# A change to a kernel

A Trainium2 kernel in raw Bass. Each change is traced through the code before it is run; then its result is given, and at the end why.

## The inputs

From the reference program:

~~~python
kernel_name = 'mk_conv_attn_hybrid_d2_conv_nchw128_r2_8d187c'
~~~

The reference program's inputs, by name, type and shape:

~~~text
x: float32 [4, 64, 32, 32]
L0_conv_gamma: float32 [64]
L0_conv_beta: float32 [64]
L0_conv_W_in: float32 [256, 64]
L0_conv_conv_w: float32 [128, 1, 4]
L0_conv_conv_b: float32 [128]
L0_conv_W_x: float32 [36, 128]
L0_conv_W_dt: float32 [128, 4]
L0_conv_b_dt: float32 [128]
L0_conv_A_log: float32 [128, 16]
L0_conv_D_skip: float32 [128]
L0_conv_W_out: float32 [64, 128]
L0_conv_W_p: float32 [64, 64]
L0_conv_b_p: float32 [64]
L0_conv_s1: float32 [1]
L0_conv_s2: float32 [1]
L1_attn_Wq: float32 [64, 64]
L1_attn_Wk: float32 [64, 64]
L1_attn_Wv: float32 [64, 64]
L1_ffn_ffn_w1: float32 [33, 19, 64, 256]
L1_ffn_ffn_b1: float32 [33, 19, 256]
L1_ffn_ffn_w2: float32 [33, 19, 256, 64]
L1_ffn_ffn_b2: float32 [33, 19, 64]
L1_ffn_wq: float32 [33, 19, 64, 64]
L1_ffn_wk: float32 [33, 19, 64, 64]
L1_ffn_wv: float32 [33, 19, 64, 64]
L1_ffn_wo: float32 [33, 19, 64, 64]
L1_ffn_attn_mask: bool [33, 19]
L1_ffn_ffn_mask: bool [33, 19]
~~~

## The kernel

This version passes the check below. Parts that the changes do not touch are left out, as marked.

~~~python
import concourse.bass as bass
from concourse import mybir
from contextlib import ExitStack
FP32 = mybir.dt.float32
BF16 = mybir.dt.bfloat16
I32 = mybir.dt.int32
U32 = mybir.dt.uint32
U8 = mybir.dt.uint8
ALU = mybir.AluOpType
ACT = mybir.ActivationFunctionType
AX = mybir.AxisListType
B, C, L = 4, 64, 1024
DI, NS, DR = 128, 16, 4
# ... lines 14 to 20 left out
SCALE = float(C) ** -0.5
IDN, PAIR, CEN, MEAN, CAUS, SELV, IOTA = 0, 128, 256, 384, 512, 640, 672
CONSTW = IOTA + 72
MASKW = -(-NSTEP * NOPS // 4)
def atleast(eng, sem, value):
    if not isinstance(value, int) or value > 0:
        eng.wait_ge(sem, value)
def settle(eng, sem, value, passed):
    eng.wait_ge(sem, value)
    eng.sem_inc(passed, 1)
def build_prepare(nc, w, inp):
    ctx = ExitStack()
    with ctx:
        def sb(name, shape, dt=FP32):
            return ctx.enter_context(nc.sbuf_tensor(name, shape, dt))
        def sem(name):
            return ctx.enter_context(nc.semaphore(name))
        xx = sb("xx", [128, B * L])
        win = sb("win", [128, 2, C])
        conv_w = sb("conv_w", [128, 4])
        nat = sb("nat", [128, 11, 128])
        NCA, NCB, NG, NBC, NDT, NO, NP, NQ, NK, NV, NX = range(11)
        wdtT = sb("wdtT", [128, 128])
        a_log = sb("a_log", [128, NS])
        stats = sb("stats", [128, B, 2, 6])
        mv = sb("mv", [128, B, 2])
        gstat = sb("gstat", [128, 2, B])
        gdev = sb("gdev", [128, B])
        grs = sb("grs", [128, B])
        z0 = [sb(f"z0_{i}", [128, L]) for i in range(2)]
        sq = [sb(f"sq_{i}", [128, L]) for i in range(2)]
        zt = [sb(f"zt_{b}", [128, L]) for b in range(B)]
        sd = [sb(f"sd_{b}", [128, L]) for b in range(B)]
        pw = [ctx.enter_context(nc.psum_tensor(f"pw{i}", [128, HALF], FP32)) for i in range(2)]
        pg = pw[0]
# ... lines 56 to 62 stand in the diff
        z0_done, dev_done, sq_done, var_done = sem("z0_done"), sem("dev_done"), sem("sq_done"), sem("var_done")
        sd_done, rs_done, zt_done, dve_x, act_x = sem("sd_done"), sem("rs_done"), sem("zt_done"), sem("dve_x"), sem("act_x")
        sel_done, code_chain = sem("sel_done"), sem("code_chain")
        mask_words = sb("mask_words", [1, 2, MASKW], I32)
        mask_bytes = mask_words[:, :, :].bitcast(U8)
        flags = sb("flags", [1, 2, NSTEP * NOPS])
        cst = w["cst"]
        block = ctx.enter_context(nc.Block())
        @block.sync
        def _(sp):
            xd = inp["x"].rearrange("b c h w -> c b (h w)")
            sp.dma_start(xx[0:C, :].rearrange("c (b t) -> c b t", b=B), xd).then_inc(x_in, 16)
            xg = inp["x"].rearrange("b (g j) h w -> j g b (h w)", j=8)
            for j in range(8):
                sp.dma_start(xx[C + 8 * j:C + 8 * j + 8, :].rearrange("g (b t) -> g b t", b=B),
                             xg[j, :, :, :]).then_inc(x_in, 16)
            sp.dma_start(win[:, :, :], inp["W_in"].rearrange("(j d) c -> d j c", j=2)).then_inc(w_in, 16)
            sp.dma_start(conv_w[:, :], inp["conv_w"].rearrange("d a k -> d (a k)")).then_inc(w_in, 16)
            for half in range(2):
                sp.dma_start(w["gam"][C * half:C * half + C, :], inp["gamma"].rearrange("(c a) -> c a", a=1)).then_inc(w_in, 16)
                sp.dma_start(w["bet"][C * half:C * half + C, :], inp["beta"].rearrange("(c a) -> c a", a=1)).then_inc(w_in, 16)
            for r in range(2):
                sp.dma_start(w["xst"][C * r:C * r + C, :].rearrange("c (p t) -> c p t", p=2),
                             inp["x"].rearrange("(p r) c h w -> r c p (h w)", r=2)[r, :, :, :]).then_inc(xst_in, 16)
            sp.wait_ge(xst_in, 32)
        @block.gpsimd
        def _(pool):
            nc.gpsimd.memset(nat[:, :, :], 0.0).then_inc(zeroed, 1)
# ... lines 91 to 100 stand in the diff
            pool.wait_ge(code_chain, 3)
            nc.gpsimd.tensor_tensor(flags[:, 0, :], flags[:, 0, :], flags[:, 1, :], ALU.add).then_inc(code_chain, 1)
            pool.wait_ge(code_chain, 4)
            nc.gpsimd.tensor_scalar(flags[:, 1, :], flags[:, 0, :], 0.0, 1000.0, ALU.is_equal, ALU.mult).then_inc(code_chain, 1)
            pool.wait_ge(code_chain, 5)
            nc.gpsimd.tensor_tensor(flags[:, 0, :], flags[:, 0, :], flags[:, 1, :], ALU.add).then_inc(code_chain, 1)
            pool.wait_ge(code_chain, 6)
            nc.gpsimd.tensor_tensor(w["code"][:, 0:n].rearrange("a (b o) -> a b o", o=NOPS),
                                    flags[:, 0, :].rearrange("a (b o) -> a b o", o=NOPS),
                                    cst[0:1, IOTA:IOTA + NSTEP].unsqueeze(2).broadcast_to((1, NSTEP, NOPS)), ALU.add).then_inc(code_chain, 1)
        @block.scalar
        def _(act):
            act.dma_start(cst[:, :], inp["consts"]).then_inc(cst_in, 16)
            act.wait_ge(zeroed, 1)
            for j, row in ((0, 0), (2, 64), (3, 96), (1, 32)):
                act.dma_start(nat[row:row + 32, NBC, :], inp["W_x"][DR:DR + 32, :]).then_inc(act_w_in, 16)
            act.dma_start(nat[0:DR, NX, :], inp["W_x"][0:DR, :]).then_inc(act_w_in, 16)
            act.dma_start(nat[:, NDT, 0:DR], inp["W_dt"]).then_inc(act_w_in, 16)
            act.dma_start(nat[0:C, NO, :], inp["W_out"]).then_inc(act_w_in, 16)
            act.dma_start(a_log[:, :], inp["A_log"]).then_inc(act_w_in, 16)
# ... lines 121 to 137 stand in the diff
            act.wait_ge(gsd_done, 1)
            nc.scalar.activation(grs[:, :], gdev[:, :], ACT.Exp, scale=-0.5).then_inc(grs_done, 1)
            def square(b):
                act.wait_ge(dev_done, b + 1)
                atleast(act, var_done, b - 1)
                nc.scalar.activation(sq[b % 2][:, :], pd[b % 2][:, :], ACT.Square).then_inc(sq_done, 1)
            def log(b):
                act.wait_ge(var_done, b + 1)
                nc.scalar.activation(sd[b][:, :], pv[:, :], ACT.Ln, bias=w["eps"][:, :]).then_inc(sd_done, 1)
            square(0)
            for b in range(B):
# ... lines 149 to 154 stand in the diff
            act.wait_ge(zeroed, 3)
            for b in range(B):
                if b + 1 < B:
                    nc.scalar.activation(sd[b + 1][:, :], sd[b + 1][:, :], ACT.Exp, scale=-0.5).then_inc(rs_done, 1)
                act.wait_ge(zt_done, b + 1)
                plain, shuffled = b * XW, (B + b) * XW
                nc.scalar.activation(w["xs"][C:128, plain + 4:plain + 4 + L], zt[b][0:C, :], ACT.Identity,
                                     bias=w["bet"][0:C, :], scale=w["gam"][0:C, :])
                nc.scalar.activation(w["xs"][0:C, shuffled + 3:shuffled + 3 + L], zt[b][C:128, :], ACT.Identity,
                                     bias=w["bet"][C:128, :], scale=w["gam"][C:128, :]).then_inc(act_x, 1)
        turns = [(NCA, w["wca"], 1.0), (NCB, w["wcb"], 1.0), (NG, w["wg"], 1.0), (NBC, w["wbc"], 0.5),
                 (NDT, wdtT, 1.0), (NO, w["wo"], 0.25), (NP, w["wp"], 1.0), (NQ, w["wq1"], 1.0),
                 (NK, w["wk1"], 1.0), (NV, w["wv1"], 1.0)]
        @block.vector
        def _(dve):
            dve.wait_ge(cst_in, 16)
            nc.vector.tensor_copy(w["sel"][:, :, :], cst[:, SELV:SELV + 32].unsqueeze(2).broadcast_to((128, 32, 128))).then_inc(sel_done, 1)
            dve.wait_ge(x_in, 16 * 9)
            for b in range(B):
                for h in range(2):
                    nc.vector.bn_stats(stats[:, b, h, :], xx[:, b * L + h * HALF:b * L + (h + 1) * HALF]).then_inc(stats_done, 1)
            dve.wait_ge(stats_done, 2 * B)
            for b in range(B):
                nc.vector.bn_aggr(mv[:, b, :], stats[:, b, :, :].rearrange("p h s -> p (h s)")).then_inc(aggr_done, 1)
            dve.wait_ge(pair_done, 1)
            nc.vector.tensor_copy(gstat[:, :, :], pg[:, 0:2 * B].rearrange("p (b s) -> p s b", s=2)).then_inc(gn_chain, 1)
            dve.wait_ge(gn_chain, 1)
            nc.vector.tensor_tensor(gdev[:, :], mv[:, :, 0], gstat[:, 0, :], ALU.subtract).then_inc(gn_chain, 1)
# ... lines 183 to 187 left out
            def group_normed(b):
                atleast(dve, dev_done, b - 1)
                nc.vector.tensor_scalar(z0[b % 2][:, :], xx[:, b * L:(b + 1) * L], gstat[:, 0, b:b + 1], grs[:, b:b + 1],
                                        ALU.subtract, ALU.mult).then_inc(z0_done, 1)
            def keep(b):
                dve.wait_ge(sq_done, b + 1)
                nc.vector.tensor_copy(zt[b][:, :], pd[b % 2][:, :]).then_inc(dev_out, 1)
# ... lines 195 to 201 left out
            dve.wait_ge(zeroed, 1)
            for slot, lo, hi in ((NCA, 3, 2), (NCB, 1, 0)):
                for part, tap in ((0, lo), (1, hi)):
                    nc.vector.tensor_scalar(nat[:, slot, C * part:C * part + C], win[:, 0, :],
                                            conv_w[:, tap:tap + 1], None, ALU.mult).then_inc(scaled, 1)
            nc.vector.tensor_copy(nat[:, NG, 0:C], win[:, 1, :]).then_inc(scaled, 1)
            def turned_out(n):
                slot, to, by = turns[n]
                dve.wait_ge(turned, n + 1)
                nc.vector.tensor_scalar(to[:, :], pw[n % 2][:, 0:128], by, None, ALU.mult).then_inc(weight_out, 1)
            dve.wait_ge(zeroed, 3)
            for b in range(B):
# ... lines 214 to 216 left out
                dve.wait_ge(dev_out, b + 1)
# ... lines 218 to 220 left out
                nc.vector.tensor_scalar(w["xs"][0:C, plain + 3:plain + 3 + L], zt[b][0:C, :], w["gam"][0:C, :],
                                        w["bet"][0:C, :], ALU.mult, ALU.add).then_inc(dve_x, 1)
                nc.vector.tensor_scalar(w["xs"][C:128, shuffled + 4:shuffled + 4 + L], zt[b][C:128, :], w["gam"][C:128, :],
                                        w["bet"][C:128, :], ALU.mult, ALU.add).then_inc(dve_x, 1)
# ... lines 225 to 228 left out
            dve.wait_ge(a_exp, 1)
            nc.vector.tensor_scalar(w["aneg"][:, :], a_log[:, :], -1.0, None, ALU.mult)
            nc.vector.tensor_scalar(w["hcb"][:, :], w["cb"][:, :], 0.5, None, ALU.mult)
            dve.wait_ge(zeroed, 4)
            for i in range(2):
                nc.vector.tensor_scalar(w["res"][:, i, 0:C], cst[:, IDN:IDN + C], w["scol"][:, i:i + 1], None, ALU.mult)
        @block.tensor
        def _(pe):
            pe.wait_ge(cst_in, 16)
            pe.wait_ge(aggr_done, B)
            nc.tensor.matmul(pg[:, 0:2 * B], cst[:, PAIR:PAIR + 128], mv[:, :, :].rearrange("p b s -> p (b s)"),
                             start=True, stop=True).then_inc(pair_done, 1)
            def deviations(b):
                pe.wait_ge(z0_done, b + 1)
                atleast(pe, dev_out, b - 1)
                atleast(pe, sq_done, b - 1)
                for h in range(2):
                    last = nc.tensor.matmul(pd[b % 2][:, h * HALF:(h + 1) * HALF], cst[:, CEN:CEN + 128],
                                            z0[b % 2][:, h * HALF:(h + 1) * HALF], start=True, stop=True)
                last.then_inc(dev_done, 1)
            def variances(b):
                pe.wait_ge(sq_done, b + 1)
                atleast(pe, sd_done, b)
                for h in range(2):
                    last = nc.tensor.matmul(pv[:, h * HALF:(h + 1) * HALF], cst[:, MEAN:MEAN + 128],
                                            sq[b % 2][:, h * HALF:(h + 1) * HALF], start=True, stop=True)
                last.then_inc(var_done, 1)
            deviations(0)
            for b in range(B):
                if b + 1 < B:
# ... lines 259 to 265 stand in the diff
            pe.wait_ge(weight_out, len(turns))
            nc.tensor.matmul(pw[0][:, 0:128], nat[:, NX, :], wdtT[:, :], start=True, stop=True).then_inc(turned, 1)
def build_scan(nc, w, inp):
    ctx = ExitStack()
    with ctx:
        def sb(name, shape, dt=FP32):
            return ctx.enter_context(nc.sbuf_tensor(name, shape, dt))
        def ps(name, shape):
            return ctx.enter_context(nc.psum_tensor(name, shape, FP32))
        def sem(name):
            return ctx.enter_context(nc.semaphore(name))
        u2 = [sb(f"u2_{i}", [DI, L]) for i in range(2)]
        gate = [sb(f"gate_{i}", [DI, L]) for i in range(2)]
        dt = [sb(f"dt_{i}", [DI, L]) for i in range(2)]
        dtu = [sb(f"dtu_{i}", [DI, L]) for i in range(2)]
        bc3 = [sb(f"bc3_{i}", [128, L], BF16) for i in range(2)]
        yg = [sb(f"yg_{i}", [DI, L]) for i in range(2)]
        da = [sb(f"da_{i}", [DI, L]) for i in range(2)]
        cc = [sb(f"cc_{i}", [DI, L]) for i in range(2)]
        hh = [sb(f"hh_{i}", [DI, L]) for i in range(2)]
        hc = [sb(f"hc_{i}", [DI, L]) for i in range(2)]
        th, xb = sb("th", [DI, L]), sb("xb", [DI, L])
        th2, xb2 = sb("th2", [DI, L]), sb("xb2", [DI, L])
        ex, one = sb("ex", [DI, L]), sb("one", [DI, L])
        ln, rl = sb("ln", [DI, L]), sb("rl", [DI, L])
        rest, yt = sb("rest", [128, L]), sb("yt", [DI, L])
        pb = [ps(f"pb_{i}", [DI, L]) for i in range(2)]
        pc = ps("pc", [DI, HALF])
        px = ps("px", [128, HALF])
        py = ps("py", [DI, L])
        b_full, c_full, c_out = sem("b_full"), sem("c_full"), sem("c_out")
        dbu_done, da_done, scan_done = sem("dbu_done"), sem("da_done"), sem("scan_done")
        hc_done, hc_used, y_free, yg_done = sem("hc_done"), sem("hc_used"), sem("y_free"), sem("yg_done")
        px_full, px_free = sem("px_full"), sem("px_free")
        u_done, g_done, e_done, one_done, lost_done, part_done, l_done, dt_done, dtu_done = (
            sem("u_done"), sem("g_done"), sem("e_done"), sem("one_done"), sem("lost_done"), sem("part_done"),
            sem("l_done"), sem("dt_done"), sem("dtu_done"))
        bc1_done, bc_chain = sem("bc1_done"), sem("bc_chain")
        xm_done, stacked = sem("xm_done"), sem("stacked")
        BC_OPS = 3
        PIECES = 8
        ident, xs = w["cst"][:, IDN:IDN + 128], w["xs"]
        def half(h):
# ... lines 309 to 320 stand in the diff
            atleast(pe, px_free, k - 1 if early else k)
            at = (s * B + b) * XW + h * HALF
            if kind == 0:
                nc.tensor.matmul(px[:, :], w["wca"][:, :], xs[:, bass.ds(at + 3, HALF)], start=True, stop=False)
                last = nc.tensor.matmul(px[:, :], w["wcb"][:, :], xs[:, bass.ds(at + 1, HALF)], start=False, stop=True)
            elif kind == 1:
                last = nc.tensor.matmul(px[:, :], w["wg"][:, :], xs[:, bass.ds(at + 3, HALF)], start=True, stop=True)
            else:
                pe.wait_ge(u_done, 2 * q + h + 1)
                last = nc.tensor.matmul(px[:, :], (w["wdt"] if kind == 2 else w["wbc"])[:, :], u2[par][:, half(h)],
                                        start=True, stop=True)
            last.then_inc(px_full, 1)
        def pe_b(pe, u, n, par, q):
            if n == 0:
                pe.wait_ge(bc_chain, BC_OPS * (q + 1))
            atleast(pe, scan_done, u - 1)
            for h in range(2):
                last = nc.tensor.matmul(pb[n % 2][:, half(h)], w["sel"][:, n, :], bc3[par][:, half(h)], start=True, stop=True)
# ... lines 339 to 344 stand in the diff
                pe.wait_ge(hc_done, u + 1)
            if n == 0:
                atleast(pe, y_free, 2 * q - 1 + h)
            nc.tensor.matmul(py[:, half(h)], ident, hc[n % 2][:, half(h)], start=(n == 0), stop=(n == NS - 1)).then_inc(hc_used, 1)
        def pe_out(pe, b, h, k):
            atleast(pe, px_free, k)
            pe.wait_ge(yg_done, 2 * b + 2)
            for s in range(2):
                nc.tensor.matmul(px[:, :], w["wo"][:, :], yg[s][:, half(h)], start=(s == 0), stop=False)
            for s in range(2):
                last = nc.tensor.matmul(px[:, :], w["res"][:, s, :], xs[:, bass.ds((s * B + b) * XW + 3 + h * HALF, HALF)],
                                        start=False, stop=(s == 1))
            last.then_inc(px_full, 1)
        def pe_units(pe, b, s, first=False, nxt=None, out=None):
            q, par = 2 * b + s, s
            for n in range(NS):
                u = NS * q + n
                m = (n - 2) % NS
                late = not (first and n < 2)
                pe_c(pe, u, n, par, 0)
                if late:
                    pe_sum(pe, u - 2, m, q if n >= 2 else q - 1, 0)
                if n < NS - 1:
                    pe_b(pe, u + 1, n + 1, par, q)
                elif nxt:
                    pe_b(pe, u + 1, 0, nxt[1], q + 1)
                pe_c(pe, u, n, par, 1)
                if late:
                    pe_sum(pe, u - 2, m, q if n >= 2 else q - 1, 1)
                if nxt and 1 <= n <= PIECES:
                    pe_piece(pe, 2 * nxt[0] + nxt[1], *nxt, n - 1)
                if out and n in (11, 12):
                    pe_out(pe, out[0], n - 11, out[1] + n - 11)
        @block.tensor
        def _(pe):
            for piece in range(PIECES):
                pe_piece(pe, 0, 0, 0, 0, piece)
            pe_b(pe, 0, 0, 0, 0)
            pe_units(pe, 0, 0, first=True, nxt=(0, 1, 0))
            with pe.Fori(0, B - 1) as b:
                pe_units(pe, b, 1, nxt=(b + 1, 0, b))
                pe_units(pe, b + 1, 0, nxt=(b + 1, 1, b), out=(b, use(2 * b + 4, 0, b)))
            b = B - 1
            pe_units(pe, b, 1)
            u = NS * NSEQ
            for back in (2, 1):
                for h in range(2):
                    pe_sum(pe, u - back, NS - back, NSEQ - 1, h)
# ... lines 393 to 399 stand in the diff
            if kind == 0:
                atleast(act, u_done, 2 * q + h - 1)
                nc.scalar.activation(th[:, half(h)], px[:, :], ACT.Tanh, bias=w["hcb"][:, :], scale=0.5)
                nc.scalar.activation(xb[:, half(h)], px[:, :], ACT.Identity, bias=w["cb"][:, :]).then_inc(px_free, 1)
            elif kind == 1:
                atleast(act, g_done, 2 * q + h - 1)
                nc.scalar.activation(th2[:, half(h)], px[:, :], ACT.Tanh, scale=0.5)
                nc.scalar.activation(xb2[:, half(h)], px[:, :], ACT.Identity).then_inc(px_free, 1)
            elif kind == 2:
                atleast(act, dt_done, q)
                nc.scalar.activation(ex[:, half(h)], px[:, :], ACT.Abs, bias=w["bdt"][:, :])
                nc.scalar.activation(rl[:, half(h)], px[:, :], ACT.Relu, bias=w["bdt"][:, :]).then_inc(px_free, 1)
# ... lines 412 to 418 stand in the diff
        def act_ln(act, q):
            act.wait_ge(one_done, 2 * q + 2)
            nc.scalar.activation(ln[:, :], one[:, :], ACT.Ln).then_inc(l_done, 1)
        def act_exp(act, u, n, par, q):
            if n == 0:
                act.wait_ge(dt_done, q + 1)
            atleast(act, scan_done, u - 1)
            nc.scalar.activation(da[n % 2][:, :], dt[par][:, :], ACT.Exp, scale=w["aneg"][:, n:n + 1]).then_inc(da_done, 1)
        def act_c(act, u, n, h):
            act.wait_ge(c_full, 2 * u + h + 1)
            if h == 0:
                atleast(act, hc_done, u - 1)
            nc.scalar.activation(cc[n % 2][:, half(h)], pc[:, :], ACT.Copy).then_inc(c_out, 1)
        def act_out(act, b, h, k):
            act.wait_ge(px_full, k + 1)
            nc.scalar.activation(w["xm"][:, bass.ds(b * L + h * HALF, HALF)], px[0:C, :], ACT.Copy).then_inc(px_free, 1)
        def act_units(act, b, s, nxt=None, out=None):
            q, par = 2 * b + s, s
            for n in range(NS):
                u = NS * q + n
                act_c(act, u, n, 0)
                if nxt and 2 <= n <= PIECES + 1:
                    act_piece(act, 2 * nxt[0] + nxt[1], nxt[1], nxt[2], n - 2)
                if out and n in (12, 13):
                    act_out(act, out[0], n - 12, out[1] + n - 12)
                act_c(act, u, n, 1)
                if n < NS - 1:
                    act_exp(act, u + 1, n + 1, par, q)
                elif nxt:
                    act_exp(act, u + 1, 0, nxt[1], q + 1)
                if nxt and n in (6, 7):
                    act_one(act, 2 * nxt[0] + nxt[1], nxt[2], n - 6)
                if nxt and n == 10:
                    act_ln(act, 2 * nxt[0] + nxt[1])
# ... lines 453 to 462 stand in the diff
                act_units(act, b, 1, nxt=(b + 1, 0, b))
                act_units(act, b + 1, 0, nxt=(b + 1, 1, b), out=(b, use(2 * b + 4, 0, b)))
            b = B - 1
            act_units(act, b, 1)
            for h in range(2):
# ... lines 468 to 474 stand in the diff
                dve.wait_ge(px_free, k + 1)
                atleast(dve, yg_done, q - 1)
                nc.vector.scalar_tensor_tensor(u2[par][:, half(h)], th[:, half(h)], 1.0, xb[:, half(h)],
                                               ALU.add, ALU.mult).then_inc(u_done, 1)
            elif kind == 1:
                dve.wait_ge(px_free, k + 1)
                atleast(dve, yg_done, q - 1)
                nc.vector.scalar_tensor_tensor(gate[par][:, half(h)], th2[:, half(h)], 1.0, xb2[:, half(h)],
                                               ALU.add, ALU.mult).then_inc(g_done, 1)
            elif kind == 3:
                dve.wait_ge(bc1_done, 2 * q + h + 1)
                if h == 0:
                    atleast(dve, bc_chain, BC_OPS * q)
                nc.vector.tensor_tensor(rest[64:128, half(h)], px[64:128, :], bc3[par][64:128, half(h)],
                                        ALU.subtract).then_inc(px_free, 1)
        def dve_lost(dve, q):
# ... lines 491 to 497 stand in the diff
            nc.vector.tensor_tensor(rest[96:128, :], rest[96:128, :], bc3[par][96:128, :], ALU.subtract).then_inc(bc_chain, 1)
            dve.wait_ge(bc_chain, base + 2)
            nc.vector.tensor_copy(bc3[par][96:128, :], rest[96:128, :]).then_inc(bc_chain, 1)
        def dve_dt(dve, q, par):
            dve.wait_ge(l_done, q + 1)
            dve.wait_ge(part_done, q + 1)
            atleast(dve, da_done, NS * (q - 1))
            nc.vector.tensor_tensor(dt[par][:, :], ln[:, :], rl[:, :], ALU.add).then_inc(dt_done, 1)
        def dve_dtu(dve, q, par):
            dve.wait_ge(dt_done, q + 1)
            atleast(dve, dbu_done, NS * (q - 1))
            nc.vector.tensor_tensor(dtu[par][:, :], dt[par][:, :], u2[par][:, :], ALU.mult).then_inc(dtu_done, 1)
        def dve_unit(dve, u, n, par, q):
            dve.wait_ge(b_full, u + 1)
            if n == 0:
                dve.wait_ge(dtu_done, q + 1)
            nc.vector.tensor_tensor(pb[n % 2][:, :], pb[n % 2][:, :], dtu[par][:, :], ALU.mult).then_inc(dbu_done, 1)
            dve.wait_ge(da_done, u + 1)
            dve.wait_ge(dbu_done, u + 1)
            atleast(dve, hc_done, u - 1)
            nc.vector.tensor_tensor_scan(hh[n % 2][:, :], da[n % 2][:, :], pb[n % 2][:, :], 0.0,
                                         ALU.mult, ALU.add).then_inc(scan_done, 1)
        def dve_y(dve, q, s, h):
            dve.wait_ge(hc_used, 2 * NS * (q + 1) - 1 + h)
            if h == 0:
                atleast(dve, yg_done, q)
            nc.vector.scalar_tensor_tensor(yt[:, half(h)], u2[s][:, half(h)], w["dsk"][:, :], py[:, half(h)],
                                           ALU.mult, ALU.add).then_inc(y_free, 1)
        def dve_units(dve, b, s, nxt=None, prev=None):
            q, par = 2 * b + s, s
            for n in range(NS):
                u = NS * q + n
                if prev and n == 2:
                    for h in range(2):
                        dve_y(dve, q - 1, prev[1], h)
                dve_unit(dve, u, n, par, q)
                if nxt:
                    qn = 2 * nxt[0] + nxt[1]
                    if 3 <= n <= 6:
                        dve_piece(dve, qn, nxt[1], nxt[2], n - 3)
                    if n in (8, 9):
                        dve_piece(dve, qn, nxt[1], nxt[2], n - 2)
                    if n == 8:
                        dve_lost(dve, qn)
                    if n == 10:
                        dve_parts(dve, qn, nxt[1], nxt[2])
                    if n == 12:
                        dve_dt(dve, qn, nxt[1])
                    if n == 13:
# ... lines 547 to 558 stand in the diff
                dve_units(dve, b + 1, 0, nxt=(b + 1, 1, b), prev=(b, 1))
            b = B - 1
            dve_units(dve, b, 1, prev=(b, 0))
            for h in range(2):
                dve_y(dve, NSEQ - 1, 1, h)
        def pool_hc(pool, u, n):
            pool.wait_ge(scan_done, u + 1)
            pool.wait_ge(c_out, 2 * u + 2)
            atleast(pool, hc_used, 2 * (u - 1))
            nc.gpsimd.tensor_tensor(hc[n % 2][:, :], hh[n % 2][:, :], cc[n % 2][:, :], ALU.mult).then_inc(hc_done, 1)
        def pool_dt(pool, q):
            settle(pool, lost_done, q + 1, pool_passed)
            nc.gpsimd.tensor_tensor(rl[:, :], rl[:, :], ex[:, :], ALU.subtract).then_inc(part_done, 1)
        def pool_gate(pool, q, s, b):
            pool.wait_ge(y_free, 2 * q + 2)
            atleast(pool, px_free, use(2 * b + 2, 0, b - 1) + 2 if not isinstance(b, int) or b > 0 else 0)
            nc.gpsimd.tensor_tensor(yg[s][:, :], yt[:, :], gate[s][:, :], ALU.mult).then_inc(yg_done, 1)
        def pool_units(pool, b, s, nxt=None, prev=None):
            q = 2 * b + s
            for n in range(NS):
                pool_hc(pool, NS * q + n, n)
                if prev and n == 2:
                    pool_gate(pool, q - 1, prev[1], prev[0])
                if nxt and n == 8:
                    pool_dt(pool, 2 * nxt[0] + nxt[1])
        @block.gpsimd
        def _(pool):
            pool_dt(pool, 0)
            pool_units(pool, 0, 0, nxt=(0, 1, 0))
# ... lines 588 to 593 left out
        def _(sp):
            sp.wait_ge(xm_done, 1)
            for r in range(2):
                sp.dma_start(w["xm2"][C * r:C * r + C, :].rearrange("c (p t) -> c p t", p=2),
                             w["xm"][:, :].rearrange("c (p r t) -> c r p t", p=2, r=2)[:, r, :, :]).then_inc(stacked, 16)
            sp.wait_ge(stacked, 32)
class Attention:
    GRP = T2C // 128
    def __init__(self, nc, ctx, w, causal):
# ... lines 603 to 613 left out
        self.o2 = sb("o2", [128, 2, C])
# ... lines 615 to 625 left out
    def before(self, eng, sem, k, g, value):
        if not (isinstance(g, int) and g == 0 and (self.causal is False or value <= 0)):
            atleast(eng, sem, value)
# ... lines 629 to 639 left out
    def pe_project(self, pe, k, src, src_wait, wq, wk, wv):
        nc = self.nc
        for c in range(4):
            src_wait(pe, c)
            for m, (wt, out) in enumerate(((wq, self.q_out), (wk, self.k_out))):
                atleast(pe, out, 4 * k + c)
                nc.tensor.matmul(self.pt[m][:, :], wt[:, :], src[:, c * HALF:(c + 1) * HALF],
                                 start=True, stop=True).then_inc(self.qk_full, 1)
        for g in range(self.GRP):
            out = (self.v_out0, self.v_out1)[g % 2]
            atleast(pe, out, 8 * k + g // 2)
            nc.tensor.matmul(self.ob[g % 2][:, 0:128], src[:, g * 128:(g + 1) * 128], wv[:, :],
                             start=True, stop=True).then_inc(self.v_full, 1)
    def act_project(self, act, k):
# ... lines 654 to 658 left out
        for g in range(1, self.GRP, 2):
            act.wait_ge(self.v_full, self.GRP * k + g + 1)
            nc.scalar.activation(self.vv[:, g, :, 0:C], self.ob[1][:, 0:128].rearrange("p (r c) -> p r c", r=2),
                                 ACT.Copy).then_inc(self.v_out1, 1)
    def dve_project(self, dve, k):
# ... lines 664 to 668 left out
        for g in range(0, self.GRP, 2):
            dve.wait_ge(self.v_full, self.GRP * k + g + 1)
            nc.vector.tensor_copy(self.vv[:, g, :, 0:C], self.ob[0][:, 0:128].rearrange("p (r c) -> p r c", r=2)).then_inc(self.v_out0, 1)
# ... lines 672 to 686 left out
    def pe_turn(self, pe, k, g, i, r):
        nc, t, n = self.nc, 2 * (self.GRP * k + g) + r, self.blocks(i)
        pe.wait_ge(self.p_done, t + 1)
        if isinstance(k, int) and isinstance(g, int) and k == 0 and g == 0 and r == 0:
            pe.wait_ge(self.k_out, 4)
        for j in range(min(n, 4)):
            if j == 0:
                atleast(pe, self.pt0_out, t)
# ... lines 695 to 697 left out
        for j in range(4, n):
            if j == 4:
                atleast(pe, self.pt1_out, self.seconds(k, g, i, r))
# ... lines 701 to 715 left out
    def pe_back(self, pe, k, g):
        nc, n = self.nc, self.GRP * k + g
        pe.wait_ge(self.o_out, 2 * n + 2)
        atleast(pe, self.ot_out, n)
# ... lines 720 to 751 left out
    def dve_output(self, dve, k, g, r):
# ... lines 753 to 755 left out
        nc.vector.reciprocal(self.rc[:, r:r + 1], self.ob[r][:, C:C + 1]).then_inc(self.rc_done, 1)
        dve.wait_ge(self.rc_done, t + 1)
        if r == 0:
            atleast(dve, self.ot_full, self.GRP * k + g)
        nc.vector.tensor_scalar(self.o2[:, r, :], self.ob[r][:, 0:C], self.rc[:, r:r + 1], None, ALU.mult).then_inc(self.o_out, 1)
# ... lines 761 to 776 left out
    def act_exp(self, act, k, g, i, r):
# ... lines 778 to 784 left out
        nc.scalar.activation(self.p[r][:, 0:n], self.s[r][:, 0:n], ACT.Exp, bias=self.nm[:, r:r + 1],
# ... lines 786 to 800 left out
    def pool_group(self, pool, k, g):
        nc = self.nc
        for r in range(2):
            t = 2 * (self.GRP * k + g) + r
            self.before(pool, self.s_full, k, g, t - 1)
            if not (isinstance(t, int) and t == 0):
                settle(pool, self.qs_ready, t, self.passed)
            rows = slice(C * r, C * r + C)
# ... lines 809 to 827 left out
    def pe_all(self, pe, k):
        if isinstance(k, int):
# ... lines 830 to 844 left out
def build_attend(nc, w, inp):
    ctx = ExitStack()
    with ctx:
        def sb(name, shape):
            return ctx.enter_context(nc.sbuf_tensor(name, shape, FP32))
        def sem(name):
            return ctx.enter_context(nc.semaphore(name))
# ... lines 852 to 854 left out
        ln_dev, ln_sq, ln_var, ln_sd, ln_rs, ln_z = (sem("ln_dev"), sem("ln_sq"), sem("ln_var"), sem("ln_sd"), sem("ln_rs"), sem("ln_z"))
        zb_done, wp_full, t1_done, t2_done = sem("zb_done"), sem("wp_full"), sem("t1_done"), sem("t2_done")
        NCH = T2C // HALF
        def col(c):
            return slice(c * HALF, (c + 1) * HALF)
# ... lines 860 to 870 left out
        def act_norm(act, call):
# ... lines 872 to 877 left out
            for c in range(NCH):
                act.wait_ge(ln_sd, NCH * call + c + 1)
                nc.scalar.activation(sd[:, col(c)], sd[:, col(c)], ACT.Exp, scale=-0.5).then_inc(ln_rs, 1)
# ... lines 881 to 894 left out
        def _(pe):
            pe_norm(pe, 0, w["xm2"], lambda eng, c: None)
            for c in range(NCH):
                pe.wait_ge(zb_done, c + 1)
                atleast(pe, t1_done, c - 1)
# ... lines 900 to 912 left out
        def _(dve):
# ... lines 914 to 918 left out
            for c in range(NCH):
                dve.wait_ge(wp_full, c + 1)
                nc.vector.scalar_tensor_tensor(t1[:, col(c)], at.pt[c % 2][:, :], w["bp"][:, :], w["xst"][:, col(c)],
# ... lines 922 to 930 left out
def build_experts(nc, w, inp, out):
    ctx = ExitStack()
    with ctx:
        def sb(name, shape, dt=FP32):
            return ctx.enter_context(nc.sbuf_tensor(name, shape, dt))
        def sem(name):
            return ctx.enter_context(nc.semaphore(name))
# ... lines 938 to 947 left out
        zeroed, att_loaded, ffn_loaded = sem("ex_zeroed"), sem("att_loaded"), sem("ffn_loaded")
        row_full, pick, word_done, word_read = sem("row_full"), sem("pick"), sem("word_done"), sem("word_read")
        wo_full, h_att, z1_full, zh_act, zh_dve, z2_full, h_ffn = (
            sem("wo_full"), sem("h_att"), sem("z1_full"), sem("zh_act"), sem("zh_dve"), sem("z2_full"), sem("h_ffn"))
        added, stored, passed = sem("added"), sem("stored"), sem("passed")
# ... lines 953 to 956 left out
        def col(c):
            return slice(c * HALF, (c + 1) * HALF)
# ... lines 959 to 985 left out
        def _(sp):
            def attend(k, e):
                for i, name in enumerate(("wq", "wk", "wv", "wo")):
                    src = inp[name].rearrange("b o i j -> i (b o) j")[:, bass.ds(e, 1), :].rearrange("i a j -> i (a j)")
                    for r in range(2):
                        s = slice(C * r, C * r + C)
                        sp.dma_start(wa[i][s, s], src).then_inc(att_loaded, 16)
            def feed(k, ka, e):
                s1 = inp["ffn_w1"].rearrange("b o i j -> i (b o) j")[:, bass.ds(e, 1), :].rearrange("i a j -> i (a j)")
                s2 = inp["ffn_w2"].rearrange("b o (m i) j -> i (b o) m j", m=2)[:, bass.ds(e, 1), :, :].rearrange("i a m j -> i (a m) j")
                sb1 = inp["ffn_b1"].rearrange("b o (m i) -> i m (b o)", m=2)
                sb2 = inp["ffn_b2"].rearrange("b o i -> i (b o)")[:, bass.ds(e, 1)]
                for r in range(2):
                    s = slice(C * r, C * r + C)
                    sp.dma_start(w1[r][s, :], s1).then_inc(ffn_loaded, 16)
                    sp.dma_start(w2[r][:, :, s], s2).then_inc(ffn_loaded, 16)
# ... lines 1002 to 1004 left out
            sp.wait_ge(zeroed, 8)
            run(sp, attend, feed)
            dst = out.rearrange("(p r) c h w -> r c p (h w)", r=2)
            for c in range(NCH):
                sp.wait_ge(added, c + 1)
                p, a = c // 2, (c % 2) * HALF
                for r in range(2):
                    sp.dma_start(dst[r, :, p, a:a + HALF], yy[C * r:C * r + C, col(c)]).then_inc(stored, 16)
            sp.wait_ge(stored, 2 * NCH * 16)
        @block.gpsimd
        def _(pool):
            for t in wa:
                nc.gpsimd.memset(t[:, :], 0.0).then_inc(zeroed, 1)
            for t in w1:
                nc.gpsimd.memset(t[:, :], 0.0).then_inc(zeroed, 1)
            for t in w2:
                nc.gpsimd.memset(t[:, :, :], 0.0).then_inc(zeroed, 1)
# ... lines 1022 to 1080 left out
        def _(dve):
# ... lines 1082 to 1100 left out
            def select(j, ka, kf, b):
# ... lines 1102 to 1115 left out
                atleast(dve, word_read, 5 * j)
# ... lines 1117 to 1126 left out
INPUTS = {"x": "x", "gamma": "L0_conv_gamma", "beta": "L0_conv_beta", "W_in": "L0_conv_W_in",
          "conv_w": "L0_conv_conv_w", "conv_b": "L0_conv_conv_b", "W_x": "L0_conv_W_x", "W_dt": "L0_conv_W_dt",
          "b_dt": "L0_conv_b_dt", "A_log": "L0_conv_A_log", "D_skip": "L0_conv_D_skip", "W_out": "L0_conv_W_out",
          "W_p": "L0_conv_W_p", "b_p": "L0_conv_b_p", "s1": "L0_conv_s1", "s2": "L0_conv_s2",
          "Wq": "L1_attn_Wq", "Wk": "L1_attn_Wk", "Wv": "L1_attn_Wv",
          "ffn_w1": "L1_ffn_ffn_w1", "ffn_b1": "L1_ffn_ffn_b1", "ffn_w2": "L1_ffn_ffn_w2", "ffn_b2": "L1_ffn_ffn_b2",
          "wq": "L1_ffn_wq", "wk": "L1_ffn_wk", "wv": "L1_ffn_wv", "wo": "L1_ffn_wo",
          "attn_mask": "L1_ffn_attn_mask", "ffn_mask": "L1_ffn_ffn_mask"}
def program(nc, inp, out):
    ctx = ExitStack()
    with ctx:
        shapes = {"cst": [128, CONSTW], "xst": [128, T2C], "gam": [128, 1], "bet": [128, 1], "bp": [128, 1],
                  "eps": [128, 1], "wp": [128, 128], "wq1": [128, 128], "wk1": [128, 128], "wv1": [128, 128],
                  "xm2": [128, T2C], "code": [1, 2 * NSTEP * NOPS + NOPS]}
        scan_only = {"xs": [128, NSEQ * XW], "cb": [128, 1], "hcb": [128, 1], "bdt": [128, 1], "dsk": [128, 1],
                     "scol": [128, 2], "aneg": [128, NS], "wca": [128, 128], "wcb": [128, 128], "wg": [128, 128],
                     "wbc": [128, 128], "wdt": [128, 128], "wo": [128, 128], "res": [128, 2, 128]}
        w = {name: ctx.enter_context(nc.sbuf_tensor("w_" + name, shape, FP32)) for name, shape in shapes.items()}
        with ExitStack() as scans:
# ... lines 1146 to 1148 left out
            build_prepare(nc, w, inp)
            with nc.sbuf_tensor("w_xm", [C, B * L], FP32) as w["xm"]:
                build_scan(nc, w, inp)
        w["t2"] = ctx.enter_context(nc.sbuf_tensor("w_t2", [128, T2C], FP32))
        w["h"] = ctx.enter_context(nc.sbuf_tensor("w_h", [128, T2C], FP32))
        build_attend(nc, w, inp)
        build_experts(nc, w, inp, out)
def constants():
# ... lines 1157 to 1160 left out
    chan = np.concatenate([np.arange(C), C + (np.arange(C) % 8) * 8 + np.arange(C) // 8])
    t[:, PAIR:PAIR + 128] = 0.5 * (chan[:, None] // 2 == chan[None, :] // 2)
    same = (r[:, None] // C == r[None, :] // C)
    t[:, MEAN:MEAN + 128] = same / C
    t[:, CEN:CEN + 128] = np.eye(128) - same / C
# ... lines 1166 to 1170 left out
def kernel(**inputs):
# ... lines 1172 to 1175 left out
    arrays, inp = {}, {}
# ... lines 1177 to 1182 left out
    for name, a in arrays.items():
        inp[name[3:]] = nc.dram_tensor(name, a.shape, mybir.dt.from_np(a.dtype), kind="ExternalInput").ap()
    out = nc.dram_tensor("out", (B, C, 32, 32), FP32, kind="ExternalOutput").ap()
    program(nc, inp, out)
    r = run_bass_kernel_spmd(nc, [arrays], core_ids=[0])
    return r.results[0]["out"]
~~~

## The check

Each version is built for the chip and then run in the instruction-level simulator with its race detector on. The run must end, and the outputs must be finite and agree with the reference within bounds. A version can fail by a data race, a semaphore race, a deadlock, NaN or inf, wrong values, a read of memory that it has not written, or a refusal by the build. The simulator fills memory that was never written with NaN and refuses most reads of bytes that still belong to an earlier tile.

## Change 1, to the kernel above

~~~diff
--- before.py
+++ after.py
@@ -56,7 +56,7 @@
         pd = [ctx.enter_context(nc.psum_tensor(f"pd_{i}", [128, L], FP32)) for i in range(2)]
         pv = ctx.enter_context(nc.psum_tensor("pv", [128, L], FP32))
         zeroed, x_in, w_in, act_w_in = sem("zeroed"), sem("x_in"), sem("w_in"), sem("act_w_in")
-        cst_in, xst_in, dev_out = sem("cst_in"), sem("xst_in"), sem("dev_out")
+        cst_in, xst_in, dev_out, pool_w_in = sem("cst_in"), sem("xst_in"), sem("dev_out"), sem("pool_w_in")
         scaled, turned, weight_out = sem("scaled"), sem("turned"), sem("weight_out")
         a_exp, stats_done, aggr_done, pair_done = sem("a_exp"), sem("stats_done"), sem("aggr_done"), sem("pair_done")
         gn_chain, gsd_done, grs_done = sem("gn_chain"), sem("gsd_done"), sem("grs_done")
@@ -91,10 +91,19 @@
             nc.gpsimd.memset(w["eps"][:, :], EPS).then_inc(zeroed, 1)
             nc.gpsimd.memset(w["xs"][:, :], 0.0).then_inc(zeroed, 1)
             nc.gpsimd.memset(w["res"][:, :, :], 0.0).then_inc(zeroed, 1)
+            for i, name in ((0, "s1"), (1, "s2")):
+                pool.dma_start(w["scol"][:, i:i + 1], inp[name].rearrange("(a c) -> a c", a=1).broadcast_to((128, 1))).then_inc(pool_w_in, 16)
+            pool.dma_start(mask_words[:, 0, :], inp["attn_mask"].rearrange("(a w) -> a w", a=1)).then_inc(pool_w_in, 16)
+            pool.dma_start(mask_words[:, 1, :], inp["ffn_mask"].rearrange("(a w) -> a w", a=1)).then_inc(pool_w_in, 16)
+            for r in range(2):
+                s = slice(C * r, C * r + C)
+                for slot, name in ((NP, "W_p"), (NQ, "Wq"), (NK, "Wk"), (NV, "Wv")):
+                    pool.dma_start(nat[s, slot, s], inp[name]).then_inc(pool_w_in, 16)
+                pool.dma_start(w["bp"][s, :], inp["b_p"].rearrange("(c a) -> c a", a=1)).then_inc(pool_w_in, 16)
             n = NSTEP * NOPS
             nc.gpsimd.memset(w["code"][:, n:], 1000.0).then_inc(code_chain, 1)
             pool.wait_ge(cst_in, 16)
-            pool.wait_ge(act_w_in, 16 * 25)
+            pool.wait_ge(pool_w_in, 16 * 14)
             nc.gpsimd.tensor_copy(flags[:, :, :], mask_bytes[:, :, 0:NSTEP * NOPS]).then_inc(code_chain, 1)
             pool.wait_ge(code_chain, 2)
             nc.gpsimd.tensor_scalar(flags[:, 1, :], flags[:, 1, :], 2.0, None, ALU.mult).then_inc(code_chain, 1)
@@ -121,17 +130,6 @@
             act.dma_start(w["cb"][:, :], inp["conv_b"].rearrange("(d a) -> d a", a=1)).then_inc(act_w_in, 16)
             act.dma_start(w["bdt"][:, :], inp["b_dt"].rearrange("(d a) -> d a", a=1)).then_inc(act_w_in, 16)
             act.dma_start(w["dsk"][:, :], inp["D_skip"].rearrange("(d a) -> d a", a=1)).then_inc(act_w_in, 16)
-            for i, name in ((0, "s1"), (1, "s2")):
-                act.dma_start(w["scol"][:, i:i + 1], inp[name].rearrange("(a c) -> a c", a=1).broadcast_to((128, 1))).then_inc(act_w_in, 16)
-            act.dma_start(mask_words[:, 0, :], inp["attn_mask"].rearrange("(a w) -> a w", a=1)).then_inc(act_w_in, 16)
-            act.dma_start(mask_words[:, 1, :], inp["ffn_mask"].rearrange("(a w) -> a w", a=1)).then_inc(act_w_in, 16)
-            for r in range(2):
-                s = slice(C * r, C * r + C)
-                for slot, name in ((NP, "W_p"), (NQ, "Wq"), (NK, "Wk"), (NV, "Wv")):
-                    act.dma_start(nat[s, slot, s], inp[name]).then_inc(act_w_in, 16)
-                act.dma_start(w["bp"][s, :], inp["b_p"].rearrange("(c a) -> c a", a=1)).then_inc(act_w_in, 16)
-            act.wait_ge(act_w_in, 16 * 25)
-            nc.scalar.activation(a_log[:, :], a_log[:, :], ACT.Exp).then_inc(a_exp, 1)
             act.wait_ge(gn_chain, 4)
             act.wait_ge(zeroed, 2)
             nc.scalar.activation(gdev[:, :], gdev[:, :], ACT.Ln, bias=w["eps"][:, :]).then_inc(gsd_done, 1)
@@ -149,6 +147,8 @@
                 if b + 1 < B:
                     square(b + 1)
                 log(b)
+            act.wait_ge(act_w_in, 16 * 11)
+            nc.scalar.activation(a_log[:, :], a_log[:, :], ACT.Exp).then_inc(a_exp, 1)
             act.wait_ge(sd_done, B)
             nc.scalar.activation(sd[0][:, :], sd[0][:, :], ACT.Exp, scale=-0.5).then_inc(rs_done, 1)
             act.wait_ge(w_in, 16 * 6)
@@ -259,7 +259,8 @@
                     deviations(b + 1)
                 variances(b)
             pe.wait_ge(scaled, 5)
-            pe.wait_ge(act_w_in, 16 * 25)
+            pe.wait_ge(act_w_in, 16 * 11)
+            pe.wait_ge(pool_w_in, 16 * 14)
             for n, (slot, _, _) in enumerate(turns):
                 atleast(pe, weight_out, n - 1)
                 nc.tensor.transpose(pw[n % 2][:, 0:128], nat[:, slot, :], cst[:, IDN:IDN + 128]).then_inc(turned, 1)
@@ -309,12 +310,16 @@
             return slice(h * HALF, (h + 1) * HALF)
         def use(q, piece, out_before):
             return PIECES * q + piece + 2 * out_before
+        def kinds(q):
+            return (0, 2, 3, 1) if isinstance(q, int) and q == 0 else (0, 1, 2, 3)
+        def place(q, kind, h):
+            return 2 * kinds(q).index(kind) + h
         def bank(q, piece):
             return pc if isinstance(q, int) and q == 0 and piece % 2 else px
         block = ctx.enter_context(nc.Block())
         pool_passed = sem("pool_passed")
         def pe_piece(pe, q, b, s, out_before, piece):
-            kind, h, par = piece // 2, piece % 2, s
+            kind, h, par = kinds(q)[piece // 2], piece % 2, s
             k = use(q, piece, out_before)
             early = isinstance(q, int) and q == 0
             px = bank(q, piece)
@@ -339,6 +344,8 @@
             last.then_inc(b_full, 1)
         def pe_c(pe, u, n, par, h):
             atleast(pe, c_out, 2 * u + h)
+            if isinstance(u, int) and u == 0 and h == 0:
+                pe.wait_ge(px_free, PIECES)
             nc.tensor.matmul(pc[:, :], w["sel"][:, NS + n, :], bc3[par][:, half(h)], start=True, stop=True).then_inc(c_full, 1)
         def pe_sum(pe, u, n, q, h):
             if h == 0:
@@ -393,7 +400,7 @@
             for h in range(2):
                 pe_out(pe, b, h, use(NSEQ, 0, b) + h)
         def act_piece(act, q, par, out_before, piece):
-            kind, h = piece // 2, piece % 2
+            kind, h = kinds(q)[piece // 2], piece % 2
             px = bank(q, piece)
             k = use(q, piece, out_before)
             act.wait_ge(px_full, k + 1)
@@ -412,7 +419,7 @@
             else:
                 nc.scalar.activation(bc3[par][:, half(h)], px[:, :], ACT.Copy).then_inc(bc1_done, 1)
         def act_one(act, q, out_before, h):
-            act.wait_ge(px_free, use(q, 4 + h, out_before) + 1)
+            act.wait_ge(px_free, use(q, place(q, 2, h), out_before) + 1)
             nc.scalar.activation(ex[:, half(h)], ex[:, half(h)], ACT.Exp, scale=-1.0).then_inc(e_done, 1)
             act.wait_ge(e_done, 2 * q + h + 1)
             nc.scalar.activation(one[:, half(h)], ex[:, half(h)], ACT.Identity, bias=1.0).then_inc(one_done, 1)
@@ -453,10 +460,11 @@
         @block.scalar
         def _(act):
             for piece in range(PIECES):
+                if piece == 6:
+                    act_ln(act, 0)
                 act_piece(act, 0, 0, 0, piece)
-                if piece in (4, 5):
-                    act_one(act, 0, 0, piece - 4)
-            act_ln(act, 0)
+                if piece in (2, 3):
+                    act_one(act, 0, 0, piece - 2)
             act_exp(act, 0, 0, 0, 0)
             act_units(act, 0, 0, nxt=(0, 1, 0))
             with act.Fori(0, B - 1) as b:
@@ -468,7 +476,7 @@
                 act_out(act, b, h, use(NSEQ, 0, b) + h)
             act.drain().then_inc(xm_done, 1)
         def dve_piece(dve, q, par, out_before, piece):
-            kind, h = piece // 2, piece % 2
+            kind, h = kinds(q)[piece // 2], piece % 2
             px = bank(q, piece)
             k = use(q, piece, out_before)
             if kind == 0:
@@ -491,7 +499,7 @@
             dve.wait_ge(one_done, 2 * q + 2)
             nc.vector.scalar_tensor_tensor(ex[:, :], one[:, :], 1.0, ex[:, :], ALU.subtract, ALU.subtract).then_inc(lost_done, 1)
         def dve_parts(dve, q, par, out_before):
-            dve.wait_ge(px_free, use(q, PIECES - 1, out_before) + 1)
+            dve.wait_ge(px_free, use(q, place(q, 3, 1), out_before) + 1)
             base = BC_OPS * q
             nc.vector.tensor_copy(bc3[par][64:128, :], rest[64:128, :]).then_inc(bc_chain, 1)
             dve.wait_ge(bc_chain, base + 1)
@@ -547,12 +555,15 @@
                         dve_dtu(dve, qn, nxt[1])
         @block.vector
         def _(dve):
-            for piece in range(PIECES):
+            for piece in range(PIECES - 2):
                 dve_piece(dve, 0, 0, 0, piece)
-            dve_lost(dve, 0)
+                if piece == 3:
+                    dve_lost(dve, 0)
             dve_parts(dve, 0, 0, 0)
             dve_dt(dve, 0, 0)
             dve_dtu(dve, 0, 0)
+            for piece in (PIECES - 2, PIECES - 1):
+                dve_piece(dve, 0, 0, 0, piece)
             dve_units(dve, 0, 0, nxt=(0, 1, 0))
             with dve.Fori(0, B - 1) as b:
                 dve_units(dve, b, 1, nxt=(b + 1, 0, b), prev=(b, 0))
~~~

### Trace

1. Hunks in order.
 - A new semaphore `pool_w_in`.
 - Pool now issues the loads of `scol`, `mask_words`, `nat` slots NP/NQ/NK/NV and `bp`, and waits on `pool_w_in`.
 - Those loads leave the scalar queue, along with `act.wait_ge(act_w_in, 16 * 25)` and the early Exp of `a_log`.
 - That Exp returns after the log loop, behind `16 * 11`.
 - PE waits on both load semaphores before the transposes.
 - `kinds` and `place` reorder sequence 0 to (0, 2, 3, 1).
 - `pe_c` waits `px_free` 8 at u = 0.
 - `act_piece`, `act_one`, `dve_piece` and `dve_parts` use the new order.
 - The scalar prologue runs `act_ln` before piece 6 and `act_one` after pieces 2 and 3.
 - The vector prologue runs `dve_lost` after piece 3, and pieces 6 and 7 after `dve_dtu`.

2. Load counts. Pool: 2 for `scol`, 2 for masks, and 2 × (4 + 1) = 10, which makes 14 and matches `16 * 14`. Scalar: 4 for NBC, then NX, NDT, NO and A_log (8), then cb, bdt and dsk, which makes 11 and matches `16 * 11`. Both constants wait for the full total, so each wait covers all its loads.

3. Do the Pool loads into `nat` follow the memset of `nat`? The writer is `nc.gpsimd.memset(nat[:, :, :], 0.0).then_inc(zeroed, 1)`. The next instructions are the memsets of `eps`, `xs` and `res`, then the `scol` and mask loads, then `pool.dma_start(nat[s, slot, s], inp[name])`. No `pool.wait_ge(zeroed, 1)` stands between them. The old place had `act.wait_ge(zeroed, 1)` ahead of its loads, and that wait did not move with them. Issue order on Pool is not completion: the Trainium skill's GPSIMD reference says consecutive Pool instructions are no barrier between the Q7 cores. Its DMA page puts the descriptor generation on a pair of those cores. Nothing on those pages holds the transfer of `W_p` back until cores 2 to 7 have finished zeroing partitions 32 to 127. The bytes of slots NP, NQ, NK and NV then have two unordered writers. Nothing later repairs this, since PE's wait on `pool_w_in` orders only the reader. The three intervening memsets add time but no order.

4. The other Pool targets. `scol`, `bp` and `mask_words` have no printed memset, so no second writer appears. The mask copy waits `pool_w_in` at 224 before reading `mask_bytes`. The scalar loads into `nat` keep their wait on `zeroed`.

5. Readers that relied on the removed 25-load wait. `hcb` reads `cb`, one of the 11 loads behind `a_exp`. `res` reads `scol`, now under `pool_w_in`, which `a_exp` no longer covers. PE waits `pool_w_in` before any transpose, so a vector wait on `turned` would carry it. The calls of `turned_out` lie in left-out lines, so their exact place is unseen. PE's last matmul needs `weight_out` at 10, so they must exist. `bp` is read only in a later block.

6. Moved Exp of `a_log`. Scalar reaches it after `log(3)`. Vector waits for `a_exp` near its end, and squares and logs need nothing from `a_exp` in the printed lines. No cycle forms here.

7. Sequence 0, pieces and banks: 0 and 1 are kind 0, 2 and 3 kind 2, 4 and 5 kind 3, 6 and 7 kind 1. Even pieces use `px`, odd pieces use `pc`. Scalar frees 0 to 3, vector frees 4 and 5 by the subtract, and scalar frees 6 and 7. PE waits `px_free` at k - 1.
 - Piece 2 waits 1 and `u_done` 1; piece 3 waits 2 and `u_done` 2.
 - Piece 4 waits 3; piece 5 waits 4. These thresholds are met by scalar releases in order.
 - Piece 6 waits 5: four scalar releases plus vector piece 4.
 - Piece 7 waits 6.

8. Can the sixth increment be the wrong one? Vector piece 5 reads `pc` and increments after `bc1_done` 2. Scalar piece 6 waits `px_full` 7, which PE piece 6 gives once `px_free` is 5. Its own guard `atleast(act, g_done, 2 * q + h - 1)` is -1 and vanishes, and `act_ln` waits only `one_done` 2. Scalar piece 6 may thus raise `px_free` from 5 to 6 while vector piece 5 still reads `pc`. PE piece 7 then overwrites `pc`. In the old order both vector releases came last, after six scalar releases in order, so the thresholds named one set of increments. Now the wait at 6 can be met by either engine. `dve_parts` waits on 6 too, with the same ambiguity over its own piece 5. This is a second fault: a semaphore race that also permits a PSUM conflict.

9. Remaining prologue waits. `act_one` waits 3 and 4, which equal `place(0, 2, h)` + 1 and are scalar's own releases. `act_ln` needs `one_done` 2, given after piece 3. `dve_lost` needs the same value. Pool's `pool_dt` follows `lost_done`, and `dve_dt` waits `l_done` and `part_done`, both obtainable before pieces 6 and 7. Vector pieces 6 and 7 wait 7 and 8, which scalar supplies once vector pieces 4 and 5 have released, and those come earlier in vector's own order. No deadlock appears. `pe_c` at u = 0 waits 8, so `pc` is free by then.

10. For q = 1 and the loop, `kinds` returns (0, 1, 2, 3) and PE waits on k, so every earlier release is in. The index forms are unchanged there.

11. Ranking. The unordered memset and loads of `nat` stand in the first block, have no wait on any schedule, and are met first. The `px_free` ambiguity comes in the scan block and would surface as a semaphore race if the first fault were not reported. The forecast is a data race on `nat` between Pool's memset and Pool's DMA writes.

Verdict before the run: it fails with a data race (chance of passing: 7 in 100).

### Result

The version failed with a data race.

~~~text
RaceCondition: Single-core race (core 0)
WRITE(nat) without proper synchronization with prior op WRITE(nat) which is Pool instruction #5, but this WRITE is only synchronized with Pool instructions through #4. The current op is SDMA packets on SWDGE queue 0 (qPoolDynamic) engines 0,1,2,3,4,5,6,7,8,9,10,11,12,13,14,15 (#4 on engine 0).
Prior Instruction I-72 :  PL Memset out=[dt.float32@nat_set:[[1408, 128], [1, 1408]]] mode=Const constant=0  update:S[zeroed]++1
Current Instruction I-80 :  PL DMACopy out=[dt.float32@nat_set+768:[[1408, 64], [1, 64]]] in=[dt.float32@in_W_p_set:[[64, 64], [1, 64]]] queue=qPoolDynamic mode=Copy oob_is_err=True cce_op=AluOpType.bypass single_packet=False ant_dge_precooked=False  update:S[pool_w_in]+=16
~~~

## Trying a fix

Step 3 of the trace found this fault. I-72 is the memset of `nat`, Pool instruction #5. I-80 is the load of `in_W_p`, whose element offset 768 is slot NP, and it is ordered only through Pool #4. The Pool loads need a wait on `zeroed`.

~~~diff
--- before.py
+++ after.py
@@ -96,4 +96,5 @@
             pool.dma_start(mask_words[:, 0, :], inp["attn_mask"].rearrange("(a w) -> a w", a=1)).then_inc(pool_w_in, 16)
             pool.dma_start(mask_words[:, 1, :], inp["ffn_mask"].rearrange("(a w) -> a w", a=1)).then_inc(pool_w_in, 16)
+            pool.wait_ge(zeroed, 1)
             for r in range(2):
                 s = slice(C * r, C * r + C)
~~~

The wait orders all eight Pool loads into `nat` after its memset. It cannot deadlock, because the memset stands earlier and waits for nothing printed. The `px_free` fault of step 8 remains: scalar piece 6 can supply the sixth increment in place of vector piece 5, for PE piece 7 and for `dve_parts`. The likeliest outcome is a semaphore race or a data race there. Chance of passing: 12 in 100.

The patched version failed with a semaphore race.

~~~text
SemaphoreRace: Activation (I-1528) increments semaphore 140:px_free from 6 to 7 and is not ordered after DVE (I-2531)'s wait for it >= 6, which can be met by DVE (I-2529) (incremented it to 6) and also by this update: on hardware the wait may pass after either.
~~~

### A second try, on top of the first

The run shows the first fault gone; the one it hid, step 8 of the trace, now shows. By the code's order, DVE's increment to 6 (I-2529) is vector piece 5's subtract, Activation's update from 6 to 7 (I-1528) is scalar piece 6, and DVE's wait for 6 (I-2531) is in `dve_parts`. PE piece 6 waits only for `k - 1` = 5, so scalar piece 6 is not ordered after vector piece 5 and could supply the sixth count. The cause is the change's order (0, 2, 3, 1), which puts scalar releases after vector ones. Six counts must precede scalar piece 6. A wait for 6 before PE piece 6 supplies that through `px_full` 7. It covers `dve_parts` and PE piece 7's wait for 6 together, so one line mends both places.

~~~diff
--- before.py
+++ after.py
@@ -325,5 +325,5 @@
             early = isinstance(q, int) and q == 0
             px = bank(q, piece)
-            atleast(pe, px_free, k - 1 if early else k)
+            atleast(pe, px_free, k - 1 if early and piece != 6 else k)
             at = (s * B + b) * XW + h * HALF
             if kind == 0:
~~~

Before PE piece 6 can issue, only pieces 0 to 5 can have raised `px_free`, so a wait for 6 counts exactly those, and both later scalar releases follow them. No cycle forms: vector pieces 4 and 5 need `bc1_done`, and `dve_lost` needs `one_done` 2, all supplied by scalar before its piece 6. The remaining risk is an unseen reader in left-out lines, such as the order of `scol` against `res`. Chance of passing: 85 in 100.

The patched version passed the check.

The run confirms both waits together; the first was tried alone, the second never was, and the patched version was not run on a chip. The patch cures both faults and keeps the moved loads and the new order of pieces. It gives up one overlap: PE piece 6 writes `px`, yet now also waits until vector piece 5 has read `pc`. The printed lines show no other place to mend.

## Why change 1 failed

The deciding rule for `nat` comes from the message and from the Trainium skill's GPSIMD reference: completion gates only what waits on the semaphore. Before the change, `act.wait_ge(zeroed, 1)` protected these loads on the scalar queue.

Whether a chip could be harmed too is not shown here.

The second fault has its own rule. An increment that a wait for at least a count did not count is safe when it is ordered after the wait, or after the increments that the wait counted. Scalar's release after piece 6 was ordered after neither. Before the change the two vector releases were the last of sequence 0, behind six scalar releases in order, so no later scalar release could stand in for one of them.

The trace in hindsight. The forecast was right. Step 3 decided the first run: it named the memset, the moved loads and the `zeroed` wait left behind on the scalar queue.

Step 8 decided the second. It called the wait at 6 on `px_free` a semaphore race and named `dve_parts` as a place that shares it; the run after the first try reported that race. Step 11 had ranked the two in the order in which they appeared.

Step 5 leaned on left-out calls of `turned_out` for the order of `scol`; the patched version keeps that arrangement, and the check accepts it.

To carry over. When loads move from one queue to another, list every wait that stood before them on the old queue, and check that each load is still ordered after the memset of the same buffer, by a wait for it on the new queue or for something ordered after it, or, when that memset was issued on the new queue itself, by a wait or an explicit drain there, since issue order is not enough. When the order of pieces changes which engine releases a shared semaphore, recheck each threshold for which increments can meet it.
